# A change to a kernel

A Trainium2 kernel in Tile for eight cores. Each change is traced through the code before it is run; then its result is given, and at the end why.

## The inputs

From the reference program:

~~~python
kernel_name = 'mk_adaln_d1_jaxref_r4_e2a5cf'
~~~

The reference program's inputs, by name, type and shape, before any split over the cores:

~~~text
L0_attn_hidden_states: bfloat16 [4, 1024, 256]
L0_attn_Wq: bfloat16 [1024, 256]
L0_attn_Wk: bfloat16 [1024, 256]
L0_attn_Wv: bfloat16 [1024, 256]
L0_attn_Wa: bfloat16 [16, 256]
L0_attn_ba: bfloat16 [16]
L0_attn_Wb: bfloat16 [16, 256]
L0_attn_bb: bfloat16 [16]
L0_attn_conv_q_w: bfloat16 [1024, 1, 4]
L0_attn_conv_q_b: bfloat16 [1024]
L0_attn_conv_k_w: bfloat16 [1024, 1, 4]
L0_attn_conv_k_b: bfloat16 [1024]
L0_attn_conv_v_w: bfloat16 [1024, 1, 4]
L0_attn_conv_v_b: bfloat16 [1024]
L0_attn_Wg: bfloat16 [1024, 256]
L0_attn_bg: bfloat16 [1024]
L0_attn_Wo: bfloat16 [256, 1024]
L0_ffn_router_w: bfloat16 [8, 256]
L0_ffn_w1: bfloat16 [8, 512, 256]
L0_ffn_b1: bfloat16 [8, 512]
L0_ffn_w2: bfloat16 [8, 256, 512]
L0_ffn_b2: bfloat16 [8, 256]
L0_c: bfloat16 [4, 256]
L0_wmod: bfloat16 [256, 1536]
~~~

## The kernel

This version passes the check below. Lines that stand in the diff are not repeated here, as marked.

~~~python
from concourse import mybir
import concourse.bass as bass
from concourse.kernels.custom_comms import collective
BF = mybir.dt.bfloat16
F32 = mybir.dt.float32
I32 = mybir.dt.int32
ACT = mybir.ActivationFunctionType
ALU = mybir.AluOpType
AX = mybir.AxisListType
def input_shard_spec():
    ab = ("core_a", "core_b")
    return {
        "L0_attn_hidden_states": (ab, None, None),
        "L0_attn_Wq": ("hbm", None),
        "L0_attn_Wk": ("hbm", None),
        "L0_attn_Wv": ("hbm", None),
        "L0_attn_Wg": ("hbm", None),
        "L0_attn_Wa": ("hbm", None),
        "L0_attn_Wb": ("hbm", None),
        "L0_attn_ba": ("hbm",),
        "L0_attn_bb": ("hbm",),
        "L0_attn_conv_q_w": ("hbm", None, None),
        "L0_attn_conv_k_w": ("hbm", None, None),
        "L0_attn_conv_v_w": ("hbm", None, None),
        "L0_attn_conv_q_b": ("hbm",),
        "L0_attn_conv_k_b": ("hbm",),
        "L0_attn_conv_v_b": ("hbm",),
        "L0_attn_bg": ("hbm",),
# ... lines 29 to 36 stand in the diff
    pid = nc.partition_id()
    x_in = ins["L0_attn_hidden_states"]
    NC_, NP, CH = 16, 4, 64
    U = NC_ * NP
    import contextlib
    es = contextlib.ExitStack()
    cst = es.enter_context(tc.sbuf_pool(name="cst", bufs=1))
    big = es.enter_context(tc.sbuf_pool(name="big", bufs=1))
    wk = es.enter_context(tc.sbuf_pool(name="wk", bufs=2))
    ps = es.enter_context(tc.psum_pool(name="ps", bufs=8))
    def psum(shape, dt=F32, name="pt"):
        t = ps.tile([128, 512], F32, name="pt", tag="pt")
        n = 1
        for s in shape[1:]:
            n *= s
        v = t[:] if dt == F32 else t[:].bitcast(dt)
        v = v[:, 0:n]
        if len(shape) == 3:
            v = v.rearrange("p (a b) -> p a b", a=shape[1])
        elif len(shape) == 4:
            v = v.rearrange("p (a b c) -> p a b c", a=shape[1], b=shape[2])
        return v
    def q3(n):
        return ins[f"L0_attn_{n}"].rearrange("(a p) -> a p", p=128)
    xt = big.tile([128, 8, 256], BF, name="xt", tag="xt")
    nc.sync.dma_start(out=xt[:, 0:4], in_=x_in[0, 0:512].rearrange("(a p) d -> p a d", p=128))
    nc.sync.dma_start(out=xt[:, 4:8], in_=x_in[0, 512:1024].rearrange("(a p) d -> p a d", p=128))
    crow = cst.tile([2, 128], BF, name="crow")
    nc.scalar.dma_start(out=crow[:], in_=ins["L0_c"][0].rearrange("(a p) -> a p", p=128))
    wab = cst.tile([16, 256], BF, name="wab")
    nc.scalar.dma_start(out=wab[0:8, :], in_=ins["L0_attn_Wa"][:, :])
    nc.scalar.dma_start(out=wab[8:16, :], in_=ins["L0_attn_Wb"][:, :])
    wmod = big.tile([128, 2, 1536], BF, name="wmod", tag="sA")
    nc.sync.dma_start(out=wmod[:], in_=ins["L0_wmod"].rearrange("(a p) n -> p a n", p=128))
    cw = {}
    for n in "kqv":
        cw[n] = cst.tile([128, 4, 4], BF, name=f"cw{n}")
        nc.scalar.dma_start(out=cw[n][:], in_=ins[f"L0_attn_conv_{n}_w"].rearrange("(a p) o k -> p a (o k)", p=128))
    abb = cst.tile([1, 16], BF, name="abb")
    nc.scalar.dma_start(out=abb[:, 0:8], in_=ins["L0_attn_ba"].rearrange("(o a) -> o a", o=1))
    nc.scalar.dma_start(out=abb[:, 8:16], in_=ins["L0_attn_bb"].rearrange("(o a) -> o a", o=1))
    brow = cst.tile([16, 128], BF, name="brow")
    for i, n in enumerate(["conv_q_b", "conv_k_b", "conv_v_b", "bg"]):
        nc.scalar.dma_start(out=brow[4 * i:4 * i + 4, :], in_=q3(n))
    WT_ = {}
    for n in "kqvg":
        WT_[n] = big.tile([128, 2, 512], BF, name=f"W{n}T", tag=f"W{n}T")
        nc.sync.dma_start_transpose(out=WT_[n][:], in_=ins[f"L0_attn_W{n}"][:, :])
    rwn = cst.tile([8, 256], BF, name="rwn")
    nc.sync.dma_start(out=rwn[:], in_=ins["L0_ffn_router_w"][:, :])
    b1n = cst.tile([32, 128], BF, name="b1n")
    nc.sync.dma_start(out=b1n[:], in_=ins["L0_ffn_b1"].rearrange("e (a p) -> (e a) p", p=128))
    b2n = cst.tile([8, 256], BF, name="b2n")
    nc.sync.dma_start(out=b2n[:], in_=ins["L0_ffn_b2"][:, :])
    hfi = pid % 2
    xo = []
    for h in range(2):
        xo.append(big.tile([128, 2, 256], BF, name=f"xo{h}"))
        nc.sync.dma_start(out=xo[h][:], in_=x_in[0, bass.ds(hfi * 256 + h * 512, 256), :].rearrange("(a p) d -> p a d", p=128))
# ... lines 96 to 105 stand in the diff
                    pattern=[[-1, 128]], channel_multiplier=1)
    identf = cst.tile([128, 128], F32, name="identf")
    V.tensor_copy(identf[:], ident[:])
    id2 = cst.tile([128, 64], BF, name="id2")
    V.tensor_tensor(id2[:], ident[:, 0:64], ident[:, 64:128], op=ALU.add)
    ones = cst.tile([128, 64], BF, name="ones")
    V.memset(ones[:], 1.0)
    zer = cst.tile([128, 64], F32, name="zer")
    V.memset(zer[:], 0.0)
    epsc = cst.tile([128, 1], F32, name="epsc")
    V.memset(epsc[:], 1e-5)
    stmp = cst.tile([128, 32], BF, name="stmp")
    G.memset(stmp[:], 1.0)
    G.affine_select(out=stmp[:], in_=stmp[:], compare_op=ALU.is_ge, fill=0.0, base=0,
                    pattern=[[-4, 32]], channel_multiplier=1)
    G.affine_select(out=stmp[:], in_=stmp[:], compare_op=ALU.is_ge, fill=0.0, base=3,
                    pattern=[[4, 32]], channel_multiplier=-1)
    selc = cst.tile([128, 16], BF, name="selc")
    V.tensor_tensor(selc[:], stmp[:, 0:16], stmp[:, 16:32], op=ALU.add)
    dm = cst.tile([128, 4], F32, name="dm")
    V.tensor_reduce(dm[:], identf[:].rearrange("p (k a) -> p a k", a=4), axis=AX.X, op=ALU.add)
    e63 = cst.tile([128, 2, 64], F32, name="e63")
    V.tensor_copy(e63[:, 0], identf[:, 63:64].to_broadcast([128, 64]))
    V.tensor_copy(e63[:, 1], identf[:, 127:128].to_broadcast([128, 64]))
    def transp(dst, src, rows, cols):
        p = psum([128, rows], BF)
        T.transpose(p[0:cols, 0:rows], src, ident[0:rows, 0:rows])
        V.tensor_copy(dst, p[0:cols, 0:rows])
    cT = cst.tile([128, 2], BF, name="cT")
    csil = cst.tile([2, 128], BF, name="csil")
    S.activation(csil[:], crow[:], ACT.Silu)
    transp(cT[:], csil[:], 2, 128)
    mp = psum([128, 8])
    for w_i, which in enumerate([0, 1, 3, 4]):
        for dt_ in range(2):
            col = which * 256 + dt_ * 128
            for kt in range(2):
                T.matmul(mp[:, w_i * 2 + dt_:w_i * 2 + dt_ + 1], wmod[:, kt, col:col + 128], cT[:, kt:kt + 1],
                         start=(kt == 0), stop=(kt == 1))
    modc = cst.tile([128, 8], F32, name="modc")
    V.tensor_copy(modc[:], mp)
    V.tensor_scalar(modc[:, 2:4], modc[:, 2:4], 1.0, None, ALU.add)
    V.tensor_scalar(modc[:, 6:8], modc[:, 6:8], 1.0, None, ALU.add)
    def layernorm_T(src, nt, dstT, off, sh_i, sc_i):
        mv = wk.tile([128, 8, 2], F32, name="mv")
        for t in range(nt):
            b6 = wk.tile([128, 6], F32, name="b6")
            V.bn_stats(b6[:], src[:, t])
            V.bn_aggr(mv[:, t], b6[:])
        rs = wk.tile([128, 8], F32, name="rs")
        S.activation(rs[:, 0:nt], mv[:, 0:nt, 1], ACT.Sqrt, bias=epsc[:])
        V.reciprocal(rs[:, 0:nt], rs[:, 0:nt])
        for t in range(nt):
            h0 = wk.tile([128, 256], BF, name="h0", bufs=3)
            V.tensor_scalar(h0[:], src[:, t], mv[:, t, 0:1], rs[:, t:t + 1], ALU.subtract, ALU.mult)
            p = psum([128, 2, 128], BF)
            for kt in range(2):
                T.transpose(p[:, kt], h0[:, kt * 128:(kt + 1) * 128], ident[:])
            for kt in range(2):
                dst = dstT[:, kt, off + t * 128:off + (t + 1) * 128]
                if kt == 0:
                    S.activation(dst, p[:, kt], ACT.Identity,
                                 bias=modc[:, sh_i + kt:sh_i + kt + 1], scale=modc[:, sc_i + kt:sc_i + kt + 1])
# ... lines 169 to 175 stand in the diff
    wabT = cst.tile([128, 2, 2, 2, 4], BF, name="wabT")
    for kt in range(2):
        p = psum([128, 16], BF)
        T.transpose(p[:, 0:16], wab[:, kt * 128:(kt + 1) * 128], ident[0:16, 0:16])
# ... lines 180 to 193 stand in the diff
        p = psum([128, 512])
        for kt in range(2):
            T.matmul(p, WT_[n][:, kt, ct * 128:(ct + 1) * 128], hT[:, kt, hf * 512:(hf + 1) * 512],
                     start=(kt == 0), stop=(kt == 1))
        V.tensor_copy(uT[n][:, ct, 3 + hf * 512:3 + (hf + 1) * 512], p)
    def make_dg(n):
        dgs = []
        dga = big.tile([128, 4, 4, 128], BF, name=f"dg{n}", tag={"k": "X", "v": "UW", "q": "Y"}[n])
        for ct in range(4):
            dg = dga[:, ct]
            G.tensor_tensor(dg, ident[:].unsqueeze(1).to_broadcast([128, 4, 128]),
                            cw[n][:, ct].unsqueeze(2).to_broadcast([128, 4, 128]), op=ALU.mult)
            dgs.append(dg)
        return dgs
    def conv(n, dgs, ct, hf):
        p = psum([128, 512])
# ... lines 210 to 216 stand in the diff
        for i in range(len(tiles)):
            if i + 1 < len(tiles):
                proj_u(n, *tiles[i + 1])
            conv(n, dgs, *tiles[i])
    def project_g(hf):
        for ct in range(4):
            p = psum([128, 512])
            for kt in range(2):
                T.matmul(p, WT_["g"][:, kt, ct * 128:(ct + 1) * 128], hT[:, kt, hf * 512:(hf + 1) * 512],
                         start=(kt == 0), stop=(kt == 1))
            S.activation(gT[:, ct, hf * 512:(hf + 1) * 512], p, ACT.Silu, bias=bcol[:, 12 + ct:13 + ct])
    dgk = make_dg("k")
    project("k", [0], dgk)
    layernorm_T(xt[:, 4:8], 4, hT, 512, 0, 2)
    zp = psum([128, 16, 8])
    for c in range(16):
        for r in range(2):
            o = zp[r * 64:(r + 1) * 64, c]
            for kt in range(2):
                T.matmul(o, hT[:, kt, c * 64:(c + 1) * 64], wabT[:, kt, r].rearrange("p a q -> p (a q)"),
                         start=(kt == 0), stop=False)
            T.matmul(o, ones[0:1, 0:64], abbp[:, r].rearrange("p a q -> p (a q)"), start=False, stop=True)
    ab = cst.tile([128, 16, 2, 4], F32, name="ab")
    S.activation(ab[:], zp.rearrange("p c (a q) -> p c a q", a=2), ACT.Sigmoid)
    project("k", [1], dgk)
    al2 = cst.tile([128, 2, 16, 4], F32, name="al2")
    V.tensor_copy(al2[:], ab[:, :, 0].unsqueeze(1).to_broadcast([128, 2, 16, 4]))
    p = psum([128, 128])
    T.transpose(p, al2[:].rearrange("p a c q -> p (a c q)"), identf[:])
    aT = cst.tile([128, 2, 64], F32, name="aT")
    V.tensor_copy(aT[:].rearrange("p a b -> p (a b)"), p)
    aH = cst.tile([128, 2, 64], BF, name="aH")
    V.tensor_copy(aH[:], aT[:])
    V.tensor_tensor(aH[64:128], aT[64:128], aH[64:128], op=ALU.subtract)
    V.memset(aH[:, :, 0:1], 0.0)
    Yx = cst.tile([128, 2, 4, 64], BF, name="Yx")
    for r in range(2):
        V.tensor_tensor(Yx[:, r], aH[:, r].unsqueeze(1).to_broadcast([128, 4, 64]),
                        dm[:].unsqueeze(2).to_broadcast([128, 4, 64]), op=ALU.mult)
    GT = cst.tile([64, 2, 64], F32, name="GT")
    YG = cst.tile([64, 2, 4, 64], BF, name="YG")
    for r in range(2):
        V.tensor_tensor_scan(GT[:, r], aT[0:64, r], zer[0:64], 1.0, ALU.mult, ALU.add)
        V.tensor_tensor(YG[:, r], GT[:, r].unsqueeze(1).to_broadcast([64, 4, 64]),
                        dm[0:64].unsqueeze(2).to_broadcast([64, 4, 64]), op=ALU.mult)
    p = psum([128, 64])
    T.transpose(p, GT[:].rearrange("p a b -> p (a b)"), identf[0:64, 0:64])
    Gam = cst.tile([128, 64], F32, name="Gam")
    V.tensor_copy(Gam[:], p)
    nGam = cst.tile([128, 64], BF, name="nGam")
    V.tensor_scalar(nGam[:], Gam[:], -1.0, None, ALU.mult)
    p = psum([128, 64])
    T.matmul(p, e63[:].rearrange("p a b -> p (a b)"), Gam[:], start=True, stop=True)
    gcb = cst.tile([128, 64], F32, name="gcb")
    V.tensor_copy(gcb[:], p)
    nrm = cst.tile([128, 64], F32, name="nrm")
    rw = cst.tile([128, 64], F32, name="rw")
    def norms(h):
# ... lines 275 to 281 stand in the diff
                    T.matmul(n2[r * 64:(r + 1) * 64, c * 4 + ct:c * 4 + ct + 1],
                             ksq[r * 64:(r + 1) * 64, c * 64:(c + 1) * 64], ones[r * 64:(r + 1) * 64, 0:1],
                             start=True, stop=True)
        us = slice(h * 32, (h + 1) * 32)
        S.activation(nrm[:, us], n2[:, 0:32], ACT.Sqrt)
        V.tensor_scalar(nrm[:, us], nrm[:, us], 1e-12, None, ALU.max)
        V.reciprocal(rw[:, us], nrm[:, us])
        V.tensor_tensor(rw[:, us], rw[:, us], rw[:, us], op=ALU.mult)
        rv = rw[:, us].rearrange("p (c q) -> p c q", q=4)
        V.tensor_tensor(rv, rv, ab[:, h * 8:(h + 1) * 8, 1], op=ALU.mult)
    zm = {}
    LV = [2, 4, 8, 16, 32]
    mtmp = cst.tile([128, 64], BF, name="mtmp")
    for m in LV:
        mtmp = wk.tile([128, 64], BF, name="mtmp")
        G.memset(mtmp[:], -1.0)
        nb = 64 // m
        v = mtmp[:].rearrange("p (b c) -> p b c", c=m)
        G.affine_select(out=v, in_=v, compare_op=ALU.is_ge, fill=0.0, base=-m,
                        pattern=[[-2 * m, nb], [0, m]], channel_multiplier=1)
        G.affine_select(out=v, in_=v, compare_op=ALU.is_ge, fill=0.0, base=2 * m - 1,
                        pattern=[[2 * m, nb], [0, m]], channel_multiplier=-1)
        z = cst.tile([128, 32], BF, name=f"zm{m}")
        V.tensor_tensor(z[:], mtmp[:, 0:32], mtmp[:, 32:64], op=ALU.add)
        zm[m] = z
    ym = cst.tile([128, 64], BF, name="ym")
    ymt = wk.tile([128, 2, 32, 2], BF, name="ymt")
    G.memset(ymt[:], 0.0)
    yv = ymt[:].rearrange("p a b e -> p (a b) e")
# ... lines 311 to 323 stand in the diff
            ug = slice(c2 * 8, c2 * 8 + 8)
            p = psum([128, 2, 256])
            pg = psum([128, 2, 256])
            for k in range(2):
                c = 2 * c2 + k
                for r in range(2):
                    T.matmul(p[r * 64:(r + 1) * 64, k], selc[:, c:c + 1].to_broadcast([128, 64]), Yx[:, r].rearrange("p a b -> p (a b)"),
                             start=True, stop=True)
                    T.matmul(pg[r * 64:(r + 1) * 64, k], selc[0:64, c:c + 1].to_broadcast([64, 64]), YG[:, r].rearrange("p a b -> p (a b)"),
                             start=True, stop=True)
            dw = wk.tile([128, 8, 64], BF, name="dw")
            G.tensor_tensor(dw[:], id2[:].unsqueeze(1).to_broadcast([128, 8, 64]),
# ... lines 336 to 369 stand in the diff
    ZB = {}
    def halves(t, hh, m):
        return t.rearrange("p u (b h c) -> p u b h c", h=2, c=m)[:, :, :, hh]
    def inverse(h):
        X = big.tile([128, 32, 64], BF, name="X", tag="X")
        Y = big.tile([128, 32, 64], BF, name="Y", tag="Y")
        for gi in range(4):
            us = slice(gi * 8, gi * 8 + 8)
            G.tensor_tensor(Y[:, us], BP[h][:, us, 0], ym[:].unsqueeze(1).to_broadcast([128, 8, 64]), op=ALU.mult)
            V.tensor_tensor(Y[:, us], Y[:, us], id2[:].unsqueeze(1).to_broadcast([128, 8, 64]), op=ALU.add)
        for gi in range(2):
            p = psum([128, 16, 64], BF)
            for u in range(16):
                for r in range(2):
                    R = slice(r * 64, (r + 1) * 64)
                    T.transpose(p[R, u], Y[R, gi * 16 + u], ident[R, R])
            S.copy(X[:, gi * 16:gi * 16 + 16], p)
        def zstep(m, gi):
            us = slice(gi * 16, (gi + 1) * 16)
            Xf = halves(X[:, us], 0, m)
            ZB[m, gi] = big.tile([128, 16, 64], BF, name="ZB", tag="ZB", bufs=4)
            G.memset(halves(ZB[m, gi][:], 1, m), 0.0)
            z = psum([128, 16, 32])
            for u in range(16):
                for r in range(2):
                    R = slice(r * 64, (r + 1) * 64)
                    T.matmul(z[R, u].rearrange("p (b c) -> p b c", c=m), BP[h][R, gi * 16 + u, 0], Xf[R, u],
                             start=True, stop=True)
            Zf = halves(ZB[m, gi][:], 0, m)
            if m == 32:
                V.tensor_tensor(Zf[:, :, 0], z, zm[m][:].unsqueeze(1).to_broadcast([128, 16, 32]), op=ALU.mult)
            else:
                V.tensor_tensor(Zf, z.rearrange("p u (b c) -> p u b c", c=m),
                                zm[m][:].rearrange("p (b c) -> p b c", c=m).unsqueeze(1).to_broadcast([128, 16, 32 // m, m]),
                                op=ALU.mult)
        def upd(m, gi):
            us = slice(gi * 16, (gi + 1) * 16)
            Xf, Ys, Zf = halves(X[:, us], 0, m), halves(Y[:, us], 1, m), halves(ZB[m, gi][:], 0, m)
            px = None
            if m < 32:
                px = psum([128, 16, 32])
                pm = px.rearrange("p u (b c) -> p u b c", c=m)
                for u in range(16):
                    for r in range(2):
                        R = slice(r * 64, (r + 1) * 64)
                        T.matmul(pm[R, u], Y[R, gi * 16 + u], Zf[R, u], start=True, stop=True)
                V.tensor_tensor(Xf, Xf, pm, op=ALU.add)
            py = psum([128, 16, 32])
            pm = py.rearrange("p u (b c) -> p u b c", c=m)
            for r in range(2):
                R = slice(r * 64, (r + 1) * 64)
                for uu in range(1):
                    T.matmul(py[R].rearrange("p u (b c) -> p (u b) c", c=m), ident[R, R],
                             Y[R, us].rearrange("p u (b h c) -> p (u b) h c", h=2, c=m)[:, :, 1],
                             start=True, stop=False, skip_group_check=True)
            for u in range(16):
                for r in range(2):
                    R = slice(r * 64, (r + 1) * 64)
                    T.matmul(pm[R, u], ZB[m, gi][R, u], Ys[R, u], start=False, stop=(u == 15), skip_group_check=True)
            S.copy(Ys, pm)
        zstep(2, 0)
        for m in LV:
            zstep(m, 1)
            upd(m, 0)
            if m < 32:
                zstep(m * 2, 0)
# ... lines 436 to 444 stand in the diff
            p = psum([128, 4, 2, 64])
            for u in range(4):
                for r in range(2):
                    R = slice(r * 64, (r + 1) * 64)
                    T.matmul(p[R, u], Y[R, gi * 4 + u], NG[h][R, gi * 4 + u], start=True, stop=True)
            S.copy(UW[:, gi * 4:gi * 4 + 4], p)
        for gi in range(8):
            p = psum([128, 4, 2, 64])
            for u in range(4):
                for r in range(2):
                    R = slice(r * 64, (r + 1) * 64)
# ... lines 456 to 461 stand in the diff
        for cl in range(8):
            c = h * 8 + cl
            sp = psum([128, 4, 64])
            for q in range(4):
                for r in range(2):
                    R = slice(r * 64, (r + 1) * 64)
                    u = cl * 4 + q
                    T.matmul(sp[R, q], BP[h][R, u, 2], UW[R, u, 0], start=(q == 0), stop=False, skip_group_check=True)
            for q in range(4):
                for r in range(2):
                    R = slice(r * 64, (r + 1) * 64)
                    u = cl * 4 + q
                    T.matmul(sp[R, q], MQ[h][R, u, 1], Sst[R, c, q], start=False, stop=(q == 3), skip_group_check=True)
            V.tensor_copy(Sst[:, c + 1], sp)
            if cl % 2 == 0:
                op = psum([128, 4, 2, 64])
            for q in range(4):
                for r in range(2):
                    R = slice(r * 64, (r + 1) * 64)
                    u = cl * 4 + q
                    T.matmul(op[R, q, cl % 2], Sst[R, c, q], MQ[h][R, u, 0], start=True, stop=False, skip_group_check=True)
# ... lines 483 to 489 stand in the diff
    def attn_out(h):
        part = nc.dram_tensor(f"att_part{h}", [512, 256], BF)
        rdd = nc.dram_tensor(f"att_red{h}", [256, 256], BF)
        att = big.tile([128, 4, 256], BF, name=f"att{h}", tag="att")
# ... lines 494 to 500 stand in the diff
        rd[h] = big.tile([128, 2, 256], BF, name=f"rd{h}", tag="WkT")
# ... lines 502 to 508 stand in the diff
        layernorm_T(x1, 2, h2T, 0, 4, 6)
        lp = psum([128, 2, 8])
        for t in range(2):
            for kt in range(2):
                T.matmul(lp[:, t], h2T[:, kt, t * 128:(t + 1) * 128], rwT[:, kt], start=(kt == 0), stop=(kt == 1))
        lg = wk.tile([128, 2, 8], F32, name="lg")
        V.tensor_copy(lg[:], lp)
        m8 = wk.tile([128, 2, 8], F32, name="m8")
        for t in range(2):
            V.max(m8[:, t], lg[:, t])
        msk = wk.tile([128, 2, 8], F32, name="msk")
        V.tensor_tensor(msk[:], lg[:], m8[:, :, 1:2].to_broadcast([128, 2, 8]), op=ALU.is_ge)
        V.tensor_tensor(lg[:], lg[:], m8[:, :, 0:1].to_broadcast([128, 2, 8]), op=ALU.subtract)
        S.activation(lg[:], lg[:], ACT.Exp)
        V.tensor_tensor(lg[:], lg[:], msk[:], op=ALU.mult)
        sm = wk.tile([128, 2], F32, name="sm")
        V.tensor_reduce(sm[:], lg[:], axis=AX.X, op=ALU.add)
        V.reciprocal(sm[:], sm[:])
        cmb = wk.tile([128, 2, 8], BF, name="cmb")
        V.tensor_tensor(cmb[:], lg[:], sm[:].unsqueeze(2).to_broadcast([128, 2, 8]), op=ALU.mult)
        combT = wk.tile([8, 256], BF, name="combT")
        p = psum([128, 2, 128], BF)
# ... lines 531 to 537 stand in the diff
                T.matmul(p[:, k], ident[0:8, e + k:e + k + 1].to_broadcast([8, 128]), combT[:], start=True, stop=True)
            V.tensor_copy(cbc[:, e:e + 2], p)
# ... lines 540 to 546 stand in the diff
                for f in range(2):
                    ft = fp * 2 + f
                    for kt in range(2):
                        T.matmul(p[:, f], w1T[:, e, kt, ft * 128:(ft + 1) * 128], h2T[:, kt], start=(kt == 0), stop=(kt == 1))
                for f in range(2):
                    ft = fp * 2 + f
                    S.activation(mid[:, f], p[:, f], ACT.Gelu, bias=b1c[:, e * 4 + ft:e * 4 + ft + 1])
                V.tensor_tensor(mid[:], mid[:], cbc[:, e].unsqueeze(1).to_broadcast([128, 2, 256]), op=ALU.mult)
# ... lines 555 to 562 stand in the diff
            V.tensor_tensor(tmp[:], fo[t], gate[:, 1], op=ALU.mult)
            V.tensor_tensor(ob[:, t], tmp[:], x1[:, t], op=ALU.add)
        nc.sync.dma_start(out=mine[h][:, :].rearrange("(a p) d -> p a d", p=128), in_=ob[:])
    def gather(h):
        collective(tc, "AllGather", ALU.bypass, [list(range(8))], [mine[h][:, :]], [every[h][:, :, :]])
        o = outs[0].rearrange("b (h f t) d -> h b f t d", h=2, f=2)
        for b in range(4):
            eng = nc.sync if b % 2 == 0 else nc.scalar
            eng.dma_start(out=o[h, b], in_=every[h][2 * b:2 * b + 2, :, :])
    dgv = make_dg("v")
    project("v", [0], dgv)
    norms(0)
    dgq = make_dg("q")
    project("q", [0], dgq)
    gram(0)
    project("v", [1], dgv)
    project("q", [1], dgq)
    Y0 = inverse(0)
    norms(1)
    project_g(0)
    project_g(1)
    gram(1)
    mats(0, Y0)
    b1c = cst.tile([128, 32], F32, name="b1c")
    transp(b1c[:], b1n[:], 32, 128)
    rwT = cst.tile([128, 2, 8], BF, name="rwT")
    for kt in range(2):
        transp(rwT[:, kt], rwn[:, kt * 128:(kt + 1) * 128], 8, 128)
    gate = cst.tile([128, 2, 256], F32, name="gate")
    for i, which in enumerate([2, 5]):
        p = psum([128, 256])
        for kt in range(2):
            T.matmul(p, cT[:, kt:kt + 1].to_broadcast([128, 128]), wmod[:, kt, which * 256:(which + 1) * 256],
                     start=(kt == 0), stop=(kt == 1))
        sg = wk.tile([128, 256], F32, name="sg", tag="ftmp")
        V.tensor_scalar(sg[:], p, 0.0, 2.0, ALU.is_ge, ALU.mult)
        V.tensor_scalar(sg[:], sg[:], -1.0, None, ALU.add)
        S.activation(gate[:, i], p, ACT.Abs)
        V.tensor_scalar(gate[:, i], gate[:, i], 0.25, None, ALU.max)
        V.tensor_tensor(gate[:, i], gate[:, i], sg[:], op=ALU.mult)
# ... lines 603 to 617 stand in the diff
~~~

## The check

Each version is built for the chip and then run in the instruction-level simulator with its race detector on. The run must end, and the outputs must be finite and agree with the reference within bounds. A version can fail by a data race, a semaphore race, a deadlock, NaN or inf, wrong values, a read of memory that it has not written, or a refusal by the build. The simulator fills memory that was never written with NaN and refuses most reads of bytes that still belong to an earlier tile. Tile gives a tile its slot at its first write; tiles of one tag take their slots in the order in which the code first writes them, while other ready work may be reordered; a deadlock over slots is found when the kernel is built.

## Change 1, to the kernel above

~~~diff
--- before.py
+++ after.py
@@ -29,8 +29,8 @@
         "L0_attn_Wo": (None, "hbm"),
         "L0_c": (ab, None),
     }
-def bc(ap, shape):
-    return ap.to_broadcast(shape)
+CLIP = 5.0
+THR = 5.0
 def kernel(tc, ins, outs):
     nc = tc.nc
     V, S, G, T = nc.vector, nc.scalar, nc.gpsimd, nc.tensor
@@ -96,10 +96,12 @@
     WoT = big.tile([128, 4, 256], BF, name="WoT")
     nc.sync.dma_start_transpose(out=WoT[:], in_=ins["L0_attn_Wo"][:, :])
     w1T = big.tile([128, 8, 2, 512], BF, name="w1T")
-    w2T = big.tile([128, 8, 4, 256], BF, name="w2T")
+    w2a = big.tile([128, 4, 4, 256], BF, name="w2a")
     for e in range(8):
         nc.sync.dma_start_transpose(out=w1T[:, e], in_=ins["L0_ffn_w1"][e])
-        nc.sync.dma_start_transpose(out=w2T[:, e], in_=ins["L0_ffn_w2"][e])
+        if e < 4:
+            nc.sync.dma_start_transpose(out=w2a[:, e], in_=ins["L0_ffn_w2"][e])
+    w2T = [w2a, None]
     ident = cst.tile([128, 128], BF, name="ident")
     V.memset(ident[:], 0.0)
     G.affine_select(out=ident[:], in_=ident[:], compare_op=ALU.not_equal, fill=1.0, base=0,
@@ -169,7 +171,7 @@
                 else:
                     V.tensor_scalar(dst, p[:, kt], modc[:, sc_i + kt:sc_i + kt + 1], modc[:, sh_i + kt:sh_i + kt + 1],
                                     ALU.mult, ALU.add)
-    hT = big.tile([128, 2, 1024], BF, name="hT")
+    hT = big.tile([128, 2, 1024], BF, name="hT", tag="hT")
     layernorm_T(xt[:, 0:4], 4, hT, 0, 0, 2)
     bcol = cst.tile([128, 16], F32, name="bcol")
     transp(bcol[:], brow[:], 16, 128)
@@ -180,14 +182,14 @@
         V.tensor_copy(wabT[:, kt].rearrange("p r a q -> p a q r"), p[:, 0:16].rearrange("p (a q r) -> p a q r", a=2, r=2))
     abbp = cst.tile([1, 2, 2, 4], BF, name="abbp")
     V.tensor_copy(abbp[:].rearrange("p r a q -> p a q r"), abb[:].rearrange("p (a q r) -> p a q r", a=2, r=2))
-    KQ = big.tile([128, 4, 2, 1024], BF, name="KQ")
-    vT = big.tile([128, 4, 1024], BF, name="vT", tag="vT")
+    KQ = [big.tile([128, 4, 2, 512], BF, name=f"KQ_{h}", tag=f"KQ{h}") for h in range(2)]
+    vT = [big.tile([128, 4, 512], BF, name=f"vT_{h}", tag=f"vT{h}") for h in range(2)]
     gT = big.tile([128, 4, 1024], BF, name="gT")
     uT = {}
     for n, tg in (("k", "NG1"), ("q", "BP1"), ("v", "MQ1")):
         uT[n] = big.tile([128, 4, 1028], BF, name=f"u{n}", tag=tg)
         V.memset(uT[n][:, :, 0:3], 0.0)
-    dst_of = {"k": lambda ct, ts: KQ[:, ct, 0, ts], "q": lambda ct, ts: KQ[:, ct, 1, ts], "v": lambda ct, ts: vT[:, ct, ts]}
+    dst_of = {"k": lambda ct, hf: KQ[hf][:, ct, 0], "q": lambda ct, hf: KQ[hf][:, ct, 1], "v": lambda ct, hf: vT[hf][:, ct]}
     bi_of = {"q": 0, "k": 1, "v": 2}
     nev = [0]
     def proj_u(n, ct, hf):
@@ -210,7 +212,7 @@
         for j in range(4):
             T.matmul(p, dgs[ct][:, j], uT[n][:, ct, hf * 512 + j:hf * 512 + j + 512], start=(j == 0), stop=(j == 3))
         bi = bi_of[n]
-        S.activation(dst_of[n](ct, slice(hf * 512, (hf + 1) * 512)), p, ACT.Silu, bias=bcol[:, bi * 4 + ct:bi * 4 + ct + 1])
+        S.activation(dst_of[n](ct, hf), p, ACT.Silu, bias=bcol[:, bi * 4 + ct:bi * 4 + ct + 1])
     def project(n, hfs, dgs):
         tiles = [(ct, hf) for hf in hfs for ct in range(4)]
         proj_u(n, *tiles[0])
@@ -275,7 +277,7 @@
         n2 = psum([128, 64])
         for ct in range(4):
             ksq = wk.tile([128, 512], BF, name="ksq", tag="kr")
-            kk = KQ[:, ct, 0, h * 512:(h + 1) * 512]
+            kk = KQ[h][:, ct, 0]
             G.tensor_tensor(ksq[:], kk, kk, op=ALU.mult)
             for c in range(8):
                 for r in range(2):
@@ -311,13 +313,16 @@
     G.affine_select(out=yv[:, :, 1], in_=yv[:, :, 1], compare_op=ALU.not_equal, fill=-1.0, base=0,
                     pattern=[[-2, 64]], channel_multiplier=1)
     V.tensor_tensor(ym[:].rearrange("p (b e) -> p b e", e=2), ymt[:, 0], ymt[:, 1], op=ALU.add)
-    BP, NG, MQ = [], [], []
-    for h in range(2):
-        BP.append(None), NG.append(None), MQ.append(None)
+    BP, NG, MQ, Dh, AB = ([None, None] for _ in range(5))
+    kap = cst.tile([128, 64], F32, name="kap")
+    kqd = [nc.dram_tensor(f"kqd{h}", [128, 4, 2, 512], BF) for h in range(2)]
     def gram(h):
         BP[h] = big.tile([128, 32, 3, 64], BF, name=f"BP_{h}", tag=f"BP{h}")
         NG[h] = big.tile([128, 32, 2, 64], BF, name=f"NG_{h}", tag=f"NG{h}")
         MQ[h] = big.tile([128, 32, 2, 64], BF, name=f"MQ_{h}", tag=f"MQ{h}")
+        Dh[h] = big.tile([128, 32, 64], BF, name=f"D_{h}", tag=("xt", "vT0")[h])
+        AB[h] = big.tile([128, 32, 2, 64], BF, name=f"AB_{h}", tag=("AB0", "KQ0")[h])
+        nc.sync.dma_start(out=kqd[h][:, :, :, :], in_=KQ[h][:])
         for cc in range(4):
             c2 = h * 4 + cc
             ul = slice(cc * 8, cc * 8 + 8)
@@ -336,34 +341,37 @@
                             rw[:, ug].unsqueeze(2).to_broadcast([128, 8, 64]), op=ALU.mult)
             G.tensor_tensor(MQ[h][:, ul, 1], id2[:].unsqueeze(1).to_broadcast([128, 8, 64]),
                             gcb[:, ug].unsqueeze(2).to_broadcast([128, 8, 64]), op=ALU.mult)
-            D = wk.tile([128, 8, 64], BF, name="D", bufs=2)
-            V.tensor_tensor_scan(D[:].rearrange("p a b -> p (a b)"), p.rearrange("p a b -> p (a b)"),
+            D = Dh[h][:, ul]
+            V.tensor_tensor_scan(D.rearrange("p a b -> p (a b)"), p.rearrange("p a b -> p (a b)"),
                                  dw[:].rearrange("p a b -> p (a b)"), 0.0, ALU.mult, ALU.add)
             for k in range(2):
                 c = 2 * c2 + k
+                cx = slice((cc * 2 + k) * 64, (cc * 2 + k + 1) * 64)
                 g = psum([128, 4, 2, 64])
                 for q in range(4):
                     for r in range(2):
                         R = slice(r * 64, (r + 1) * 64)
-                        T.matmul(g[R, q], KQ[R, q, 0, c * 64:(c + 1) * 64], KQ[R, q, :, c * 64:(c + 1) * 64],
+                        T.matmul(g[R, q], KQ[h][R, q, 0, cx], KQ[h][R, q, :, cx],
                                  start=True, stop=True)
                 V.tensor_tensor(BP[h][:, cc * 8 + k * 4:cc * 8 + k * 4 + 4, 0:2], g,
                                 D[:, k * 4:(k + 1) * 4].unsqueeze(2).to_broadcast([128, 4, 2, 64]), op=ALU.mult)
             for k in range(2):
                 c = 2 * c2 + k
-                V.tensor_tensor(MQ[h][:, cc * 8 + k * 4:cc * 8 + k * 4 + 4, 0], KQ[:, :, 1, c * 64:(c + 1) * 64],
+                V.tensor_tensor(MQ[h][:, cc * 8 + k * 4:cc * 8 + k * 4 + 4, 0], KQ[h][:, :, 1, (cc * 2 + k) * 64:(cc * 2 + k + 1) * 64],
                                 pg[:, k].rearrange("p (q t) -> p q t", q=4), op=ALU.mult)
             pk = psum([128, 8, 64], BF)
             pv = psum([128, 8, 64], BF)
             for k in range(2):
-                c = 2 * c2 + k
+                cx = slice((cc * 2 + k) * 64, (cc * 2 + k + 1) * 64)
                 for q in range(4):
                     for r in range(2):
                         R = slice(r * 64, (r + 1) * 64)
-                        T.transpose(pk[R, k * 4 + q], KQ[R, q, 0, c * 64:(c + 1) * 64], ident[R, R])
-                        T.transpose(pv[R, k * 4 + q], vT[R, q, c * 64:(c + 1) * 64], ident[R, R])
+                        T.transpose(pk[R, k * 4 + q], KQ[h][R, q, 0, cx], ident[R, R])
+                        T.transpose(pv[R, k * 4 + q], vT[h][R, q, cx], ident[R, R])
             kr = wk.tile([128, 8, 64], BF, name="kr")
             S.copy(kr[:], pk)
+            S.activation(AB[h][:, ul, 1], pk, ACT.Abs)
+            V.tensor_reduce(kap[:, ug], AB[h][:, ul, 1], axis=AX.X, op=ALU.max)
             V.tensor_tensor(BP[h][:, ul, 2], pk, D[:, :, 63:64].to_broadcast([128, 8, 64]), op=ALU.mult)
             G.tensor_tensor(NG[h][:, ul, 1], kr[:], nGam[:, ug].unsqueeze(2).to_broadcast([128, 8, 64]), op=ALU.mult)
             V.tensor_tensor(NG[h][:, ul, 0], pv, nrm[:, ug].unsqueeze(2).to_broadcast([128, 8, 64]), op=ALU.mult)
@@ -436,9 +444,11 @@
             upd(m, 1)
         return Y
     Sst_ = [None]
-    yg = [None]
+    yg = [None, None]
     UWs = [None, None]
+    WTs = [None, None]
     def mats(h, Y):
+        WTs[h] = big.tile([128, 32, 64], BF, name="WTt", tag="X")
         UW = big.tile([128, 32, 2, 64], BF, name="UW", tag="UW")
         UWs[h] = UW
         for gi in range(8):
@@ -456,6 +466,14 @@
                     T.matmul(p[R, u], UW[R, gi * 4 + u, 1], BP[h][R, gi * 4 + u, 1:3], start=True, stop=True)
             mq = MQ[h][:, gi * 4:gi * 4 + 4]
             V.tensor_tensor(mq, mq, p, op=ALU.add)
+    def mats_b(h, Y):
+        for gi in range(4):
+            p = psum([128, 8, 64])
+            for u in range(8):
+                for r in range(2):
+                    R = slice(r * 64, (r + 1) * 64)
+                    T.matmul(p[R, u], NG[h][R, gi * 8 + u, 1], Y[R, gi * 8 + u], start=True, stop=True)
+            S.copy(WTs[h][:, gi * 8:gi * 8 + 8], p)
     def scan(h):
         UW = UWs[h]
         Sst = Sst_[0]
@@ -483,7 +501,141 @@
                     T.matmul(op[R, q, cl % 2], UW[R, u, 0], BP[h][R, u, 1], start=False, stop=True, skip_group_check=True)
             if cl % 2 == 1:
                 ts = slice((c - 1) * 64, (c + 1) * 64)
-                V.tensor_tensor(yg[0][:, :, ts], op.rearrange("p q k t -> p q (k t)"), gT[:, :, ts], op=ALU.mult)
+                tl = slice((cl - 1) * 64, (cl + 1) * 64)
+                V.tensor_tensor(yg[h][:, :, tl], op.rearrange("p q k t -> p q (k t)"), gT[:, :, ts], op=ALU.mult)
+    onesf = cst.tile([128, 64], F32, name="onesf")
+    V.memset(onesf[:], 1.0)
+    flags = [None, None]
+    def bound(h):
+        UW, Sst = UWs[h], Sst_[0]
+        us = slice(h * 32, h * 32 + 32)
+        rc = wk.tile([128, 32, 2], F32, name="rc", bufs=1)
+        for cc in range(4):
+            ul = slice(cc * 8, cc * 8 + 8)
+            up = psum([128, 8, 64])
+            for r in range(2):
+                R = slice(r * 64, (r + 1) * 64)
+                T.matmul(up[R], ident[R, R], UW[R, ul, 0], start=True, stop=False, skip_group_check=True)
+            for k in range(8):
+                for r in range(2):
+                    R = slice(r * 64, (r + 1) * 64)
+                    T.matmul(up[R, k], WTs[h][R, cc * 8 + k], Sst[R, h * 8 + cc * 2 + k // 4, k % 4], start=False, stop=(k == 7),
+                             skip_group_check=True)
+            ua = wk.tile([128, 8, 64], BF, name="ua", tag="kr")
+            S.activation(ua[:], up, ACT.Abs)
+            mu = wk.tile([128, 8], F32, name="mu")
+            V.tensor_reduce(mu[:], ua[:], axis=AX.X, op=ALU.max)
+            G.tensor_tensor(AB[h][:, ul, 0], ua[:], kap[:, h * 32 + cc * 8:h * 32 + cc * 8 + 8].unsqueeze(2).to_broadcast([128, 8, 64]),
+                            op=ALU.mult)
+            G.tensor_tensor(AB[h][:, ul, 1], AB[h][:, ul, 1], mu[:].unsqueeze(2).to_broadcast([128, 8, 64]), op=ALU.mult)
+            for j in range(2):
+                pb = psum([128, 4, 2, 64])
+                for k in range(4):
+                    u = cc * 8 + j * 4 + k
+                    for r in range(2):
+                        R = slice(r * 64, (r + 1) * 64)
+                        T.matmul(pb[R, k], Dh[h][R, u], AB[h][R, u], start=True, stop=True)
+                V.tensor_reduce(rc[:, cc * 8 + j * 4:cc * 8 + j * 4 + 4], pb, axis=AX.X, op=ALU.max)
+        sm = wk.tile([128, 32], F32, name="smx", bufs=1)
+        V.tensor_reduce(sm[:], Sst[:, h * 8:h * 8 + 8].rearrange("p c q i -> p (c q) i"), axis=AX.X, op=ALU.max,
+                        apply_absolute_value=True)
+        p = psum([128, 128])
+        T.transpose(p[0:32], sm[:], identf[:])
+        s2 = wk.tile([32, 2], F32, name="s2", bufs=1)
+        V.tensor_reduce(s2[:], p[0:32].rearrange("p (r j) -> p r j", r=2), axis=AX.X, op=ALU.max)
+        p = psum([128, 32])
+        for r in range(2):
+            T.matmul(p[r * 64:(r + 1) * 64], s2[:, r:r + 1].to_broadcast([32, 64]), identf[0:32, 0:32], start=True, stop=True)
+        tb = wk.tile([128, 32], F32, name="tb", bufs=1)
+        V.tensor_tensor(tb[:], p, Gam[:, us], op=ALU.mult)
+        V.tensor_tensor(sm[:], rc[:, :, 0], rc[:, :, 1], op=ALU.min)
+        V.tensor_tensor(tb[:], tb[:], sm[:], op=ALU.add)
+        V.tensor_scalar(tb[:], tb[:], THR, 0.5, ALU.is_le, ALU.is_lt)
+        bad = wk.tile([128, 8], F32, name="bad", bufs=1)
+        V.tensor_reduce(bad[:], tb[:].rearrange("p (c q) -> p c q", q=4), axis=AX.X, op=ALU.add)
+        p = psum([128, 8])
+        T.matmul(p[0:1], onesf[:, 0:1], bad[:], start=True, stop=True)
+        fl = cst.tile([1, 9], F32, name=f"fl{h}")
+        V.tensor_copy(fl[:, 0:8], p[0:1])
+        V.tensor_reduce(fl[:, 8:9], p[0:1], axis=AX.X, op=ALU.add)
+        fli = cst.tile([1, 1], I32, name=f"fli{h}")
+        V.tensor_copy(fli[:], fl[:, 8:9])
+        flags[h] = (fl, fli)
+    def guard(h):
+        fl, fli = flags[h]
+        Sst = Sst_[0]
+        fv = nc.values_load(fli[0:1, 0:1], min_val=0, max_val=65536, skip_runtime_bounds_check_because="a count")
+        with tc.If(fv > 0):
+            sc = [big.tile([128, 2, 4, 64], F32, name=f"sc{i}", tag="ZB", bufs=4) for i in range(4)]
+            pA = psum([128, 2, 4, 64])
+            pB = psum([128, 4, 64])
+            pu, pv = pA[:, 0], pA[:, 1]
+            po = pB[:, :, 0]
+            sd = big.tile([128, 2, 4, 64], F32, name="sd", tag="att")
+            S32, K32 = sc[0][:, 0], sc[0][:, 1]
+            Q32, Abc = sc[1][:, 0], sc[1][:, 1]
+            Wk, m1 = sc[2][:, 0], sc[2][:, 1]
+            z, zmx = sc[3][:, 0], sc[3][:, 1]
+            yo, wv = sd[:, 0], sd[:, 1]
+            kqc = big.tile([128, 4, 2, 64], BF, name="kqc", tag="WgT")
+            dirty = cst.tile([128, 1], F32, name=f"dirty{h}")
+            run = cst.tile([1, 1], F32, name=f"run{h}")
+            runi = cst.tile([1, 1], I32, name=f"runi{h}")
+            V.memset(dirty[:], 0.0)
+            for cl in range(8):
+                c = h * 8 + cl
+                V.tensor_tensor(run[:], fl[:, cl:cl + 1], dirty[0:1], op=ALU.add)
+                V.tensor_copy(runi[:], run[:])
+                rv = nc.values_load(runi[0:1, 0:1], min_val=0, max_val=65536, skip_runtime_bounds_check_because="a count")
+                with tc.If(rv > 0):
+                    nc.sync.dma_start(out=kqc[:], in_=kqd[h][:, :, :, cl * 64:(cl + 1) * 64])
+                    V.tensor_copy(K32, kqc[:, :, 0])
+                    V.tensor_copy(Q32, kqc[:, :, 1])
+                    V.tensor_copy(S32, Sst[:, c])
+                    V.memset(zmx, 0.0)
+                    for src, dst in ((ab[:, c, 0], Abc), (rw[:, c * 4:c * 4 + 4], Wk)):
+                        V.tensor_tensor(m1, id2[:].unsqueeze(1).to_broadcast([128, 4, 64]),
+                                        src.unsqueeze(2).to_broadcast([128, 4, 64]), op=ALU.mult)
+                        p = pB
+                        for r in range(2):
+                            R = slice(r * 64, (r + 1) * 64)
+                            T.matmul(p[R], onesf[R], m1[R], start=True, stop=True)
+                        V.tensor_copy(dst, p)
+                    V.tensor_tensor(Wk, Wk, K32, op=ALU.mult)
+                    with tc.For_i(0, 64) as t:
+                        ic = wk.tile([128, 1], BF, name="ic")
+                        V.tensor_copy(ic[:], id2[:, bass.ds(t, 1)])
+                        kc, qc = wv[:, 0, 0:4], wv[:, 0, 4:8]
+                        V.tensor_copy(kc.unsqueeze(2), K32[:, :, bass.ds(t, 1)])
+                        V.tensor_copy(qc.unsqueeze(2), Q32[:, :, bass.ds(t, 1)])
+                        for r in range(2):
+                            R = slice(r * 64, (r + 1) * 64)
+                            T.matmul(pv[R], ic[R].to_broadcast([64, 64]), NG[h][R, cl * 4:cl * 4 + 4, 0],
+                                     start=True, stop=True)
+                            for q in range(4):
+                                T.matmul(pu[R, q], kc[R, q:q + 1].to_broadcast([64, 64]), S32[R, q],
+                                         start=True, stop=True)
+                        V.tensor_tensor(m1, pu, Abc[:, :, bass.ds(t, 1)].to_broadcast([128, 4, 64]), op=ALU.mult)
+                        V.tensor_tensor(m1, pv, m1, op=ALU.subtract)
+                        V.tensor_tensor(m1, m1, Wk[:, :, bass.ds(t, 1)].to_broadcast([128, 4, 64]), op=ALU.mult)
+                        V.tensor_tensor(z, S32, Abc[:, :, bass.ds(t, 1)].to_broadcast([128, 4, 64]), op=ALU.mult)
+                        V.tensor_tensor(z, z, m1, op=ALU.add)
+                        V.tensor_scalar(S32, z, CLIP, -CLIP, ALU.min, ALU.max)
+                        V.tensor_tensor(z, z, z, op=ALU.mult)
+                        V.tensor_tensor(zmx, zmx, z, op=ALU.max)
+                        for r in range(2):
+                            R = slice(r * 64, (r + 1) * 64)
+                            for q in range(4):
+                                T.matmul(po[R, q:q + 1], S32[R, q], qc[R, q:q + 1], start=True, stop=True)
+                        V.tensor_copy(yo[:, :, bass.ds(t, 1)], po.unsqueeze(2))
+                    V.tensor_copy(Sst[:, c + 1], S32)
+                    V.tensor_tensor(yg[h][:, :, cl * 64:(cl + 1) * 64], yo, gT[:, :, c * 64:(c + 1) * 64], op=ALU.mult)
+                    V.tensor_scalar(zmx, zmx, CLIP * CLIP, None, ALU.is_gt)
+                    zr = wv[:, 0, 0:1]
+                    V.tensor_reduce(zr, zmx.rearrange("p q i -> p (q i)"), axis=AX.X, op=ALU.add)
+                    p = pB[:, 0, 0:1]
+                    T.matmul(p[0:1], onesf[:, 0:1], zr, start=True, stop=True)
+                    V.tensor_tensor(dirty[0:1], dirty[0:1], p[0:1], op=ALU.add)
     red = []
     rd, x1 = [None] * 2, [None] * 2
     PAIRS = [[0, 1], [2, 3], [4, 5], [6, 7]]
@@ -494,7 +646,7 @@
         for t in range(4):
             p = psum([128, 256])
             for q in range(4):
-                T.matmul(p, yg[0][:, q, h * 512 + t * 128:h * 512 + (t + 1) * 128], WoT[:, q], start=(q == 0), stop=(q == 3))
+                T.matmul(p, yg[h][:, q, t * 128:(t + 1) * 128], WoT[:, q], start=(q == 0), stop=(q == 3))
             V.tensor_tensor(att[:, t], p, gate[:, 0], op=ALU.mult)
         nc.sync.dma_start(out=part[:, :].rearrange("(a p) d -> p a d", p=128), in_=att[:])
         collective(tc, "ReduceScatter", ALU.add, PAIRS, [part[:, :]], [rdd[:, :]])
@@ -502,7 +654,7 @@
         nc.sync.dma_start(out=rd[h][:], in_=rdd[:, :].rearrange("(a p) d -> p a d", p=128))
     mine = [nc.dram_tensor(f"mine{h}", [256, 256], BF) for h in range(2)]
     every = [nc.dram_tensor(f"every{h}", [8, 256, 256], BF) for h in range(2)]
-    def moe(h):
+    def moe_a(h, n0):
         x1 = big.tile([128, 2, 256], F32, name="x1", tag="WqT")
         V.tensor_tensor(x1[:], xo[h][:], rd[h][:], op=ALU.add)
         h2T = big.tile([128, 2, 256], BF, name="h2T", tag="WvT")
@@ -531,7 +683,7 @@
         for t in range(2):
             T.transpose(p[0:8, t], cmb[:, t], ident[:])
         V.tensor_copy(combT[:], p[0:8].rearrange("p a b -> p (a b)"))
-        cbc = big.tile([128, 8, 256], BF, name="cbc", tag="xt")
+        cbc = big.tile([128, 8, 256], BF, name="cbc", tag="hT")
         for e in range(0, 8, 2):
             p = psum([128, 2, 256])
             for k in range(2):
@@ -540,7 +692,12 @@
         fo = [psum([128, 256]) for _ in range(2)]
         for t in range(2):
             T.matmul(fo[t], combT[:, t * 128:(t + 1) * 128], b2n[:], start=True, stop=False)
-        for e in range(8):
+        st = dict(h=h, x1=x1, h2T=h2T, cbc=cbc, fo=fo)
+        moe_e(st, 0, n0)
+        return st
+    def moe_e(st, e0, e1):
+        h2T, cbc, fo = st["h2T"], st["cbc"], st["fo"]
+        for e in range(e0, e1):
             for fp in range(2):
                 p = psum([128, 2, 256])
                 mid = wk.tile([128, 2, 256], BF, name="mid", bufs=3)
@@ -555,8 +712,11 @@
                 for f in range(2):
                     ft = fp * 2 + f
                     for t in range(2):
-                        T.matmul(fo[t], mid[:, f, t * 128:(t + 1) * 128], w2T[:, e, ft], start=False,
+                        T.matmul(fo[t], mid[:, f, t * 128:(t + 1) * 128], w2T[e // 4][:, e % 4, ft], start=False,
                                  stop=(e == 7 and ft == 3))
+    def moe_b(st, n0):
+        moe_e(st, n0, 8)
+        h, x1, fo = st["h"], st["x1"], st["fo"]
         ob = big.tile([128, 2, 256], BF, name=f"ob{h}")
         for t in range(2):
             tmp = wk.tile([128, 256], F32, name="ftmp")
@@ -603,15 +763,26 @@
     Sst = big.tile([128, 17, 4, 64], BF, name="Sst", tag="sA")
     Sst_[0] = Sst
     V.memset(Sst[:, 0], 0.0)
-    yg[0] = big.tile([128, 4, 1024], BF, name="yg", tag="vT")
+    yg[0] = big.tile([128, 4, 512], BF, name="yg0", tag="vT1")
     scan(0)
+    mats_b(0, Y0)
+    bound(0)
+    w2T[1] = big.tile([128, 4, 4, 256], BF, name="w2b", tag="KQ1")
+    for e in range(4, 8):
+        nc.sync.dma_start_transpose(out=w2T[1][:, e - 4], in_=ins["L0_ffn_w2"][e])
+    Y1 = inverse(1)
+    guard(0)
     attn_out(0)
-    Y1 = inverse(1)
+    yg[1] = big.tile([128, 4, 512], BF, name="yg1", tag="xt")
     mats(1, Y1)
     scan(1)
+    mats_b(1, Y1)
+    bound(1)
+    st0 = moe_a(0, 4)
+    guard(1)
     attn_out(1)
-    moe(0)
+    moe_b(st0, 4)
     gather(0)
-    moe(1)
+    moe_b(moe_a(1, 4), 4)
     gather(1)
     es.close()
~~~

### Trace

1. Hunks in order.
 - The helper `bc` goes; `CLIP` and `THR` arrive.
 - `w2T` becomes `w2a` (experts 0 to 3) plus a later `w2b`.
 - `hT` gets an explicit tag.
 - `KQ` and `vT` are split by half under tags KQ0, KQ1, vT0, vT1; `dst_of`, `conv`, `norms` and `gram` are re-indexed.
 - `gram` gains `Dh` (tags xt, vT0), `AB` (AB0, KQ0), `kap` and the DRAM copies `kqd`; tile `D` goes.
 - `mats` creates `WTt` (tag X); `mats_b` fills it.
 - `scan` writes `yg[h]`.
 - `bound` and `guard` are new, with `tc.If` and `For_i`; tags ZB, att and WgT are reused.
 - `attn_out` reads `yg[h]`; `moe` is split into `moe_a`, `moe_e`, `moe_b`; `cbc` moves to tag hT.
 - The driver sequence is reordered.

2. Removed names. The printed lines and the diff together cover the whole body. Every broadcast there is spelled `.to_broadcast`, so `bc` has no caller. No undivided `KQ[:, ct`, `vT[:, ct, ts]` or `w2T[:, e` is left after the edits. Closed.

3. Half indices. For hf=1, `proj_u` writes `uT` at 3+512 onward, `conv` reads from 512+j, and the destination is `KQ[1][:, ct, 0]`, 512 columns against a PSUM result of 512. In `gram(1)` with cc=0, k=0, `cx` is 0:64, which is the old column 512, and `c2 = 4` still gives `ug` 32:40. At cc=3, k=1, `cx` is 448:512. Right for first and last.

4. Space. Out: 8192 B (half of `w2T`) and 2 × 1024 B (`D`). In: `AB0`, 32·2·64·2 = 8192 B. `KQ` 2 × 8192 and `vT` 2 × 4096 equal their old totals. New constants: `kap` 256, `onesf` 256, and per-half scalars that are a few hundred bytes even padded to 32 B. New work tiles: `rc` 256, `smx` 128, `tb` 128, and small ones. That is below the 2048 B freed. Reused tags fit: `Dh` 4096 in xt and vT0; `AB[1]` 8192 in KQ0; `w2b` 8192 in KQ1; `yg` 4096; each `sc` 2048 in ZB; `sd` 2048 in att; `kqc` 1024 in WgT; `cbc` 4096 in hT. No growth.

5. Does any reused tag meet a still-needed tenant?
 - xt: the last read of `xt` is the second `layernorm_T`, before `gram(0)`. `Dh[0]` is last read in `bound(0)`; `yg[1]` is first written in `scan(1)`. In order.
 - vT0 and KQ0: read in `gram(0)`, `norms(0)` and the `kqd[0]` DMA; replaced in `gram(1)`.
 - vT1 and KQ1: read in `gram(1)`; replaced by `yg0` in `scan(0)` and by `w2b`.
 - X: X of `inverse(0)`, then `WTt` (first write in `mats_b(0)`, last read in `bound(0)`), then X of `inverse(1)`. `Y0` also ends at `mats_b(0)`, before `inverse(1)` rewrites Y.
 - UW: `UWs[0]` ends in `bound(0)`; `mats(1)` comes later.
 - hT: last read in `project_g(1)`; `cbc` follows.
 All orders are acyclic.

6. Moe split. `x1` (WqT), `h2T` (WvT), `cbc` and two `fo` banks stay live across `guard(1)` and `attn_out(1)`. `attn_out(1)` uses WkT and att, neither of which is among them, and `rd[0]` was consumed at the start of `moe_a(0)`. `moe_a(1, 4)` runs only after `moe_b(st0, 4)`. Experts run 0..3, then 4..7; `w2T[e // 4][:, e % 4, ft]` at e=7 gives `w2b[:, 3]`, and `stop` falls at e==7, ft==3. `w2T[1]` is assigned before `moe_b`. Accumulation survives the interval because other tiles lie in other banks: `psum` hands out whole 512-fp32 tiles, and the Trainium skill's PSUM page confines a `first_mm` clear to its own bank. Eight slots less two leave six; `guard` needs two and `attn_out` rotates. No slot cycle.

7. `bound` shapes. `up[R]` receives UW as [64, 8, 64], 512 columns, with start=True, then eight accumulations of 64. W is Yᵀ·NG1, so its transpose is NG1ᵀ·Y, which is exactly `mats_b`'s operand order; `up` is U + W·S. State index for cc=3, k=7: `Sst[R, h*8+7, 3]`, written by `scan(h)`. `pb` is 4·2·64 = 512 columns and reduces to [128, 4, 2], matching the `rc` slice. `kap` and `AB[...,1]` are written in `gram` for every `ul`. GpSimd touches only `ua`, `kap`, `AB` and `mu`, all SBUF. Legal.

8. Remainder of `bound`. The transpose of `sm` [128, 32] goes to 32 partitions, fp32 with `identf`. `s2` [32, 2] is broadcast as lhsT against `identf[0:32, 0:32]`, giving column n = s2[n, r]. `(tb <= 5) < 0.5` gives 1 where the bound fails. The count is at most 4096, below 65536, and exact in fp32 and int32. PSUM inputs are one per Vector instruction.

9. `guard` body: is anything read unwritten? K32, Q32, S32 and zmx are filled before use, Abc and Wk by the diagonal matmuls, m1 before each use, kc and qc in the loop, and `yo` column by column for t=0..63. If chunk cl=0 is skipped and cl=3 runs, all of these are rewritten within that block, except `dirty`, whose memset precedes the chunk loop. `NG[h][..., 0]` survives from `gram`. Step 0 reads column 0 and step 63 column 63. The fp32 matmuls have both operands fp32; the `pv` matmul has both bf16.

10. Values of the slow path. NG0 is v·nrm and rw is beta/nrm², so m1 = rw·K·(v·nrm − a·kᵀS), added to a·S, is the gated delta step with normalised keys; the clip follows, then the output from clipped S. When a clip happened, `dirty` forces later chunks in the half; `scan(1)` starts after `guard(0)` from the corrected `Sst[:, 8]`. Without any flag, results equal the fast path, which is the earlier arithmetic. A conservative flag only spends time.

11. Two matmuls into one bank from different row tiles? r=0 writes partitions 0..63, r=1 writes 64..127, so the quadrants differ. The PSUM page's collision condition is bank × quadrant, so none. `pA` and `pB` are reused serially through data dependencies that Tile tracks.

12. Transposing DMAs for `w2b` sit on the sync queue before the first collective and wait only on KQ1's readers in `gram(1)`, the `kqd[1]` store included. The `kqd` load inside the `If` follows that DRAM store, a tracked dependence. No cycle. The per-core branch contains no collective, so cores cannot diverge around one.

13. Open risk: a `For_i` nested in two `If`s, tiles first written inside an untaken branch, and about 18 `values_load` results. The Trainium skill does not say how these behave; no printed line breaks.

14. Forecast: no fault was found. The riskiest new access is the PSUM and ZB use inside `guard` while `fo` is live; it is closed by separate whole-bank tiles and by rewriting every operand in the block that reads it. A pass is expected, with the conditional machinery as the residual doubt.

Verdict before the run: it passes the check (chance of passing: 75 in 100).

### Result

The version passed the check.

## Why change 1 passed

A near version deadlocked:

~~~text
concourse.bass_interp.DeadlockException: Deadlock detected!
Tile pt_6101 (needed by I-6074, BassTileConditionalBlock from kernel.py::568) is waiting for a slot of tag 'pt' (without tag= or offset=, a tile's tag is its name) of pool 'ps' (bufs=8); only 2 of that tag's slots are held (by pt_5959, pt_5960), but this control-flow block can't start until as many are free as its body uses.
If the tiles on a line above must be live at the same time, raise bufs= for their tag or give some of them another tag.
Core 0, ins I-6719, InstMatmult from kernel.py::648 deadlocked waiting for instruction I-6237, InstTensorTensor from kernel.py::631 to complete in instruction I-6719
[cut]
~~~

From that version to this one:

~~~diff
--- before.py
+++ after.py
@@ -568,4 +568,8 @@
         with tc.If(fv > 0):
             sc = [big.tile([128, 2, 4, 64], F32, name=f"sc{i}", tag="ZB", bufs=4) for i in range(4)]
+            pA = psum([128, 2, 4, 64])
+            pB = psum([128, 4, 64])
+            pu, pv = pA[:, 0], pA[:, 1]
+            po = pB[:, :, 0]
             sd = big.tile([128, 2, 4, 64], F32, name="sd", tag="att")
             S32, K32 = sc[0][:, 0], sc[0][:, 1]
@@ -593,5 +597,5 @@
                         V.tensor_tensor(m1, id2[:].unsqueeze(1).to_broadcast([128, 4, 64]),
                                         src.unsqueeze(2).to_broadcast([128, 4, 64]), op=ALU.mult)
-                        p = psum([128, 4, 64])
+                        p = pB
                         for r in range(2):
                             R = slice(r * 64, (r + 1) * 64)
@@ -605,6 +609,4 @@
                         V.tensor_copy(kc.unsqueeze(2), K32[:, :, bass.ds(t, 1)])
                         V.tensor_copy(qc.unsqueeze(2), Q32[:, :, bass.ds(t, 1)])
-                        pu = psum([128, 4, 64])
-                        pv = psum([128, 4, 64])
                         for r in range(2):
                             R = slice(r * 64, (r + 1) * 64)
@@ -622,5 +624,4 @@
                         V.tensor_tensor(z, z, z, op=ALU.mult)
                         V.tensor_tensor(zmx, zmx, z, op=ALU.max)
-                        po = psum([128, 4])
                         for r in range(2):
                             R = slice(r * 64, (r + 1) * 64)
@@ -633,5 +634,5 @@
                     zr = wv[:, 0, 0:1]
                     V.tensor_reduce(zr, zmx.rearrange("p q i -> p (q i)"), axis=AX.X, op=ALU.add)
-                    p = psum([128, 1])
+                    p = pB[:, 0, 0:1]
                     T.matmul(p[0:1], onesf[:, 0:1], zr, start=True, stop=True)
                     V.tensor_tensor(dirty[0:1], dirty[0:1], p[0:1], op=ALU.add)
~~~

The riskiest place is `guard(1)`. `moe_a(0, 4)` leaves the two `fo` accumulators open in PSUM, and only `moe_b(st0, 4)`, after `guard(1)` and `attn_out(1)`, closes them. So 8 - 2 = 6 slots of tag `pt` can be free at `with tc.If(fv > 0):`.

The message states the deciding rule: a control-flow block cannot start until as many slots are free as its body uses. The passing body asks for two, `pA` and `pB`, from which it slices `pu`, `pv`, `po` and both `p` views; 2 + 2 fits in 8.

The near version called `psum` inside the block: six per chunk (`p` twice, `pu`, `pv`, `po`, the last `p`), 48 over eight unrolled chunks. Six would have fitted, so the counted need exceeded one chunk's; likely it was all eight slots. The exact count is not printed.

The held pair `pt_5959`, `pt_5960` is likely `fo`. By the diff's offsets, I-6719 is the `attn_out` matmul on `yg[h]`, waiting for I-6237, the block's write `V.tensor_tensor(yg[h]...`. The matmuls that finish `fo`, and the reads in `moe_b` that end its use, come after that matmul in the code, and those matmuls need the `p` tiles of `moe_e` for experts 4 to 7, which share tag `pt` and so take their slots in code order, behind the block's and `attn_out(1)`'s; so the block likely waits for slots that are freed only after them. No `pt` tile is held open across `guard(0)` in this way.

On a chip. No chip run of this version is shown, and a pass in the simulator leaves that open.

The trace in hindsight. The forecast was right. Step 6 decided it: "Eight slots less two leave six; guard needs two" is the count on which the near version fails. It did not name the rule that a block needs its slots free before it starts.

Step 12 is false in "wait only on KQ1's readers in gram(1)": `norms(1)` also reads `KQ[1]`, through `kk = KQ[h][:, ct, 0]`. It comes earlier in the code, so no cycle follows.

Step 13 left builder behaviour open: the pass settles that the nested `If`, the `For_i` and the 18 `values_load` calls build and that the run ends. Whether the inputs ever took the guarded branch is not shown.

To carry over. When PSUM tiles are allocated inside a `tc.If` body, count the slots that the whole unrolled body uses and add the tiles held open across the block, here `fo`. Where such tiles are held open and the body does not use them, as here, the sum must fit `bufs`, and scratch taken once at the top of the body and sliced keeps it small.
